# A change to a kernel

A Trainium2 kernel in raw Bass. Each change is traced through the code before it is run; then its result is given, and at the end why.

## The inputs

From the reference program:

~~~python
kernel_name = 'mk_vit_tower_cls_d1_tok_img1024_r4_4debcc'
~~~

The reference program's inputs, by name, type and shape:

~~~text
x: float32 [4, 1, 512, 256]
cls_tok: float32 [1, 1, 256]
L0_tok_w_qkv: float32 [768, 256]
L0_tok_b_qkv: float32 [768]
L0_tok_w_out: float32 [256, 256]
L0_tok_b_out: float32 [256]
L0_attn_Wq: float32 [256, 256]
L0_attn_Wk: float32 [256, 256]
L0_attn_Wv: float32 [256, 256]
L0_attn_Wo: float32 [256, 256]
L0_attn_gn_weight: float32 [256]
L0_attn_gn_bias: float32 [256]
L0_ffn_U1: float32 [256, 64]
L0_ffn_V1: float32 [64, 1024]
L0_ffn_b1: float32 [1024]
L0_ffn_U2: float32 [1024, 64]
L0_ffn_V2: float32 [64, 256]
L0_ffn_b2: float32 [256]
~~~

## The kernel

This version passes the check below. Parts that the changes do not touch are left out, as marked.

~~~python
from contextlib import ExitStack
import concourse.bass as bass
from concourse import mybir
ALU = mybir.AluOpType
ACT = mybir.ActivationFunctionType
F32 = mybir.dt.float32
BF16 = mybir.dt.bfloat16
AX = mybir.AxisListType.X
B, S, D = 4, 512, 256
P = 128
QT = S // P
KC = D // P
NH, HD = 16, 16
HG = 4
NG = NH // HG
STEPS = NH * QT
GS = HG * QT
HH = NH // 2
PARTS = 6
KR = PARTS * HD
KM = KR + 2
Q_PART = [0, 0, 1, 1, 0, 2]
K_PART = [0, 1, 0, 1, 2, 0]
RH, RD = 8, 32
RQ = 4
RANK, FF = 64, 1024
FT = FF // P
EPS = 1e-5
AHEAD = 20
PV_LAG = 3
FRONT = [("wq", KC * D), ("wk", KC * D), ("wv", KC * D), ("qbias", KC), ("kbias", KC), ("vbias", D), ("ident", P)]
REST = [("wout", KC * D), ("bout", D), ("rwq", KC * D), ("rwk", KC * D), ("rwv", KC * D), ("rwo", KC * D),
        ("gq", KC * S), ("gk", KC * S), ("causal", P), ("blocks", P), ("headmean", P), ("gnw", KC), ("gnb", KC),
        ("u1", KC * P), ("b1", FT), ("u2", FT * RANK), ("v2", D), ("b2", D)]
AT = {
    "FQ0": 10, "FK0": 10, "FQ1": 14, "FK1": 14, "FV0": 22, "FV1": 22,
    "VT0": 6, "VT1": 6, "OP0": 8, "OP1": 8, "HT0": 13, "HT1": 13, "RQ0": 16, "RQ1": 16, "RK0": 17, "RK1": 17,
    "RV0": 18, "RV1": 18, "KT0": 21, "KT1": 21, "KV0": 23, "KV1": 23,
    "RA0": 26, "RA1": 29, "GM": 33, "GV": 35, "WO0": 38, "WO1": 38, "HU0": 45, "HU1": 45, "U1": 48,
    "H0": 53, "H1": 53, "H2": 53, "H3": 53, "H4": 53, "H5": 53, "H6": 53, "H7": 53, "U2": 54, "V0": 57, "V1": 57,
}
FRONT_STAGES = ("FQ0", "FK0", "FQ1", "FK1", "FV0", "FV1", "SQ0", "SK0", "SQ1", "SK1")
BESIDE = {"SQ0": 11, "SK0": 12, "SQ1": 15, "SK1": 16, "LA": 9, "SS": 24, "GZ": 36, "LB": 39}
CHUNKS = [("A0", "A1"), ("Y0", "A2", "Y1", "A3"), ("Y2", "Y3")]
CLS_START = {30: "C0", 35: "C1", 36: "C2", 41: "C3", 46: "C4"}
CLS_END = {"CW": 39, "CT": 46, "CU": 47, "CH": 53, "CQ": 55, "CV": 58}
def stages(it):
    out = []
    for t in range(STEPS):
        step = STEPS * it + t
        if it == 0 and t in CLS_START:
            out.append((t, CLS_START[t], 0))
        if step >= GS + 4 and (step - GS - 4) % GS == 0 and (step - GS - 4) // GS < B * NG:
            out.append((t, "NR", (step - GS - 4) // GS))
        for name, at in (*AT.items(), *BESIDE.items()):
            if at != t:
                continue
            if name in FRONT_STAGES:
                if 0 <= it + 1 < B:
                    out.append((t, name, it + 1))
            elif 0 <= it - 1 < B and name not in ("RA0", "RA1"):
                out.append((t, name, it - 1))
        for ft in range(2):
            if 0 <= it - 1 < B and 0 <= t - AT[f"RA{ft}"] < len(CHUNKS):
                out += [(t, f"{n[0]}{ft}{n[1]}", it - 1) for n in CHUNKS[t - AT[f"RA{ft}"]]]
        if it == B:
            out += [(t, name, 0) for name, at in CLS_END.items() if at == t]
        if (step + 4) % GS == 0 and 0 <= (step + 4) // GS < B * NG:
            out.append((t, "MT", (step + 4) // GS))
    return out
def repeat(ap, axis, n):
    shape = list(ap.shape)
    shape[axis] = n
    return ap.broadcast_to(shape)
def offsets(pack):
    at, out = 0, {}
    for name, n in pack:
        out[name] = slice(at, at + n)
        at += n
    return out, at
def vit_tower(nc, xt, front, rest, v1, cls, out):
    foff, fcols = offsets(FRONT)
    roff, rcols = offsets(REST)
    use = {}
    for it in range(-1, B + 1):
        for _, name, b in stages(it):
            key = (name[:2], b) if name[0] == "Y" else (name, b)
            if key not in use and name not in BESIDE:
                use[key] = (len(use) % 3, len(use) // 3)
    with ExitStack() as ctx:
        def sb(name, shape, dt=F32):
            return ctx.enter_context(nc.sbuf_tensor(name, shape, dt))
        def sem(name):
            return ctx.enter_context(nc.semaphore(name))
        fpack = sb("fpack", [P, fcols])
        rpack = sb("rpack", [P, rcols])
        def w(name, split=None):
            ap = fpack[:, foff[name]] if name in foff else rpack[:, roff[name]]
            return ap.rearrange("p (a b) -> p a b", a=split) if split else ap
        wq, wk, wv = w("wq", KC), w("wk", KC), w("wv", KC)
        wout, rwq, rwk, rwv, rwo = w("wout", KC), w("rwq", KC), w("rwk", KC), w("rwv", KC), w("rwo", KC)
        gq, gk = w("gq", KC), w("gk", KC)
        u1, u2 = w("u1", KC), w("u2", FT)
        ident = w("ident")
        identb = sb("identb", [P, P], BF16)
        v1p = sb("v1p", [P, 3, FF], BF16)
# ... lines 107 to 116 left out
        mrows = sb("mrows", [2 * GS, P], BF16)
        oT = sb("oT", [P, S])
        rsum = sb("rsum", [P, QT, HG])
        vals = sb("vals", [P, QT, D])
        h = sb("h", [P, QT, D])
        hn = sb("hn", [P, QT, D])
        hT = sb("hT", [P, KC, S])
        bst = sb("bst", [P, QT, 6])
        mv = sb("mv", [P, QT, 2])
        rstd = sb("rstd", [P, QT])
        mhalf = sb("mhalf", [P, QT])
        hbias = sb("hbias", [P, 2, KC])
        qblk = sb("qblk", [P, KC, RQ, S])
        state = sb("state", [P, KC, 4, P])
        zc = sb("zc", [P, KC, B])
        gst = sb("gst", [P, KC, 2, 6])
        gmv = sb("gmv", [P, KC, 2])
        gmu = sb("gmu", [P, KC])
        gd = sb("gd", [P, KC])
        gvar = sb("gvar", [P, KC])
        grs = sb("grs", [P, KC])
        gscale = sb("gscale", [P, KC])
        gshift = sb("gshift", [P, KC])
        pA = sb("pA", [P, S], BF16)
        pB = sb("pB", [P, S], BF16)
        pr = sb("pr", [P, S])
        qT = pr
        hid = sb("hid", [P, FT, S])
        v1f = hid[:, 2:4, :].rearrange("p a b -> p (a b)")
        rqT, rkT = hid[:, 0:2, :], hid[:, 2:4, :]
        rv = hid[:, 4:6, :].rearrange("p a (c n) -> p (a c) n", n=D)
        ktok = hid[:, 6:8, :].rearrange("p a (c n) -> p (a c) n", n=D)
        amask = qkf[:, :, :].rearrange("p a (j n) -> p a j n", j=RQ)
        y = sb("y", [P, KC, S + 1])
        kvm = y[:, :, 0:3 * P].rearrange("p f (c n) -> p f c n", c=3)
        z = sb("z", [P, KC, S + 1])
        vT = z[:, :, 0:S]
        clsrow = sb("clsrow", [B, D])
        crow = sb("crow", [B, 4, D])
        cst = sb("cst", [B, 6])
        cmv = sb("cmv", [B, 4])
        cT = sb("cT", [P, 2, KC, B])
        one = sb("one", [P, 1])
        cP = sb("cP", [P, B])
        cA = sb("cA", [P, 2, B], BF16)
        chid = sb("chid", [P, FT, B])
        cQ = sb("cQ", [P, B])
        st_ps = ctx.enter_context(nc.psum_tensor("st_ps", [P, 2, S], F32))
        mx_ps = ctx.enter_context(nc.psum_tensor("mx_ps", [P, 2, S], F32))
        pv_ps = ctx.enter_context(nc.psum_tensor("pv_ps", [P, S], F32))
        ps = [ctx.enter_context(nc.psum_tensor(f"ps{i}", [P, S], F32)) for i in range(3)]
        front_in, rest_in, cls_in = sem("front_in"), sem("rest_in"), sem("cls_in")
        x_in = sem("x_in")
        full = [sem(f"full{i}") for i in range(3)]
        drained = [sem(f"drained{i}") for i in range(3)]
        max_full, max_done = sem("max_full"), sem("max_done")
        st_full, exp_done = sem("st_full"), sem("exp_done")
        pv_done, o_ready = sem("pv_done"), sem("o_ready")
        m_split, m_rows = sem("m_split"), sem("m_rows")
        qk_parts = sem("qk_parts")
        rep = [sem("rep0"), sem("rep1")]
        v_half = sem("v_half")
        ln_stats, ln_rstd, ln_done = sem("ln_stats"), sem("ln_rstd"), sem("ln_done")
        hb_done = sem("hb_done")
        qblk_in = sem("qblk_in")
        states = sem("states")
        y_chunk = sem("y_chunk")
        g_mean, g_dev, g_rstd, z_done, zc_done = sem("g_mean"), sem("g_dev"), sem("g_rstd"), sem("z_done"), sem("zc_done")
        p_rest, p_parts = sem("p_rest"), sem("p_parts")
        out_done = sem("out_done")
        consts, vconst = sem("consts"), sem("vconst")
        ones_done, zeros_done = sem("ones_done"), sem("zeros_done")
        c_hn, c_rstd, c_row, c_gelu, c_out, c_var = (sem("c_hn"), sem("c_rstd"), sem("c_row"), sem("c_gelu"),
                                                       sem("c_out"), sem("c_var"))
        c_cp = sem("c_cp")
        v_chain, p_chain = sem("v_chain"), sem("p_chain")
        def bank(key):
            return ps[use[key][0]]
        def wait_full(eng, key):
            i, n = use[key]
            eng.wait_ge(full[i], n + 1)
        def wait_drained(eng, key):
            i, n = use[key]
            eng.wait_ge(drained[i], n + 1)
        def wait_free(pe, key):
            i, n = use[key]
            if n:
                pe.wait_ge(drained[i], n)
        def inc_full(ins, key):
            ins.then_inc(full[use[key][0]], 1)
        def inc_drained(ins, key):
            ins.then_inc(drained[use[key][0]], 1)
        vcount, pcount = [0], [0]
        def vlink(ins):
            vcount[0] += 1
            ins.then_inc(v_chain, 1)
            nc.vector.wait_ge(v_chain, vcount[0])
        def plink(ins):
            pcount[0] += 1
            ins.then_inc(p_chain, 1)
            nc.gpsimd.wait_ge(p_chain, pcount[0])
        walk = [(it, t, STEPS * it + t, [(n, b) for u, n, b in stages(it) if u == t])
                for it in range(-1, B + 1) for t in range(STEPS)]
        block = ctx.enter_context(nc.Block())
        @block.sync
        def _(sp):
            sp.dma_start(fpack[:, :], front).then_inc(front_in, 16)
            sp.dma_start(xT[:, :, :], xt[0]).then_inc(x_in, 16)
            sp.dma_start(clsrow[:, :], cls).then_inc(cls_in, 16)
            sp.dma_start(rpack[:, :], rest).then_inc(rest_in, 16)
            sp.dma_start(v1f, v1).then_inc(rest_in, 16)
            for it, t, step, todo in walk:
                for half in range(2):
                    b = it + 1 - half
                    if not (t == (32 if half == 0 else 0) and 0 <= b < B):
                        continue
                    if b:
                        sp.wait_ge(st_full, STEPS * b - (STEPS // 2 if half == 0 else 0))
                    for i, (dst, part) in enumerate(((qr, Q_PART), (kr, K_PART))):
                        sp.wait_ge(qk_parts, 4 * b + 2 * half + i + 1)
                        for g in range(PARTS):
                            sp.dma_start(dst[HD * g:HD * (g + 1), HH * half:HH * (half + 1), :],
                                         split[:, i, part[g], half, :]).then_inc(rep[half], 16)
                for name, b in todo:
                    if name == "MT":
                        wait_drained(sp, (name, b))
                        if b >= NG:
                            sp.wait_ge(st_full, GS * (b - NG + 1))
                        g = b % NG
                        for i in range(2):
                            sp.dma_start(qr[KR + i:KR + i + 1, HG * g:HG * (g + 1), :],
                                         mrows[GS * i:GS * (i + 1), :]).then_inc(m_rows, 16)
                    if name == "FV1" and b + 1 < B:
                        wait_full(sp, (name, b))
                        sp.dma_start(xT[:, :, :], xt[b + 1]).then_inc(x_in, 16)
                    if name == "RQ1":
                        wait_drained(sp, ("RQ0", b))
                        wait_drained(sp, ("RQ1", b))
                        sp.wait_ge(zeros_done, 1)
                        if b:
                            wait_full(sp, ("A13", b - 1))
                        for j in range(RQ):
                            sp.dma_start(qblk[RD * j:RD * (j + 1), :, j, :],
                                         rqT[RD * j:RD * (j + 1), :, :]).then_inc(qblk_in, 16)
                    if name in ("V0", "V1"):
                        i = int(name[1])
                        wait_drained(sp, (name, b))
                        sp.dma_start(out[b, 1 + i * 2 * P:1 + (i + 1) * 2 * P, :].rearrange("(a p) n -> p a n", p=P),
                                     hn[:, 2 * i:2 * i + 2, :]).then_inc(out_done, 16)
                    if name == "CV":
                        sp.wait_ge(c_out, 1)
                        sp.dma_start(out[:, 0, :], crow[:, 2, :]).then_inc(out_done, 16)
            sp.wait_ge(out_done, 16 * (2 * B + 1))
        @block.tensor
        def _(pe):
            def mm(o, a, b, start, stop, check=False):
                return nc.tensor.matmul(o, a, b, start=start, stop=stop, skip_group_check=check)
            def tokens_out(key, lhs, weights, i):
                o = bank(key)
                for a in range(2):
                    for k in range(KC):
                        last = mm(o[:, a * D:(a + 1) * D], lhs[:, k, (2 * i + a) * P:(2 * i + a + 1) * P],
                                  weights[:, k, :], k == 0, k == KC - 1)
                inc_full(last, key)
            def features_out(key, weights, rhs, ft):
                o = bank(key)
                for k in range(KC):
                    last = mm(o[:, :], weights[:, k, ft * P:(ft + 1) * P], rhs[:, k, :], k == 0, k == KC - 1)
                inc_full(last, key)
            def transposes(keys, src, ready=None, before=0):
                for q in range(QT):
                    if ready:
                        pe.wait_ge(ready, before + q + 1)
                    for ft in range(KC):
                        if q == 0:
                            wait_free(pe, keys[ft])
                        last = nc.tensor.transpose(bank(keys[ft])[:, q * P:(q + 1) * P],
                                                   src[:, q, ft * P:(ft + 1) * P], ident)
                        if q == QT - 1:
                            inc_full(last, keys[ft])
            def stage(name, b):
                key = (name[:2], b) if name[0] == "Y" else (name, b)
                if name in ("VT1", "HT1", "HU1") or name in BESIDE:
                    return
                if name in ("VT0", "HT0", "HU0"):
                    keys = [(name[:2] + str(ft), b) for ft in range(KC)]
                    if name == "VT0":
                        wait_drained(pe, ("NR", NG * b + NG - 1))
                        transposes(keys, vals)
                    else:
                        transposes(keys, hn, ln_done, QT * (2 * b + (name == "HU0")))
                    return
                if name[0] != "Y" or name[2] == "0":
                    wait_free(pe, key)
                o = bank(key)
                if name == "MT":
                    pe.wait_ge(m_split, b + 1)
                    pe.wait_ge(consts, 3)
                    inc_full(nc.tensor.transpose(o[:, 0:P // 2].bitcast(BF16)[0:2 * GS, :],
                                                 mparts[:, :, :].rearrange("p a b -> p (a b)"), identb[:, :]), key)
                elif name == "NR":
                    pe.wait_ge(o_ready, b + 1)
                    for q in range(QT):
                        last = nc.tensor.transpose(o[:, q * P:(q + 1) * P], oT[:, q * P:(q + 1) * P], ident)
                    inc_full(last, key)
                elif name in ("FQ0", "FQ1", "FK0", "FK1"):
                    if name == "FQ0":
                        pe.wait_ge(front_in, 16)
                        pe.wait_ge(x_in, 16 * (b + 1))
                    features_out(key, wq if name[1] == "Q" else wk, xT, int(name[2]))
                elif name in ("FV0", "FV1"):
                    tokens_out(key, xT, wv, int(name[2]))
                elif name in ("OP0", "OP1"):
                    if name == "OP0":
                        pe.wait_ge(rest_in, 32)
                        wait_drained(pe, ("VT0", b))
                        wait_drained(pe, ("VT1", b))
                    tokens_out(key, vT, wout, int(name[2]))
                elif name in ("RQ0", "RQ1", "RK0", "RK1"):
                    if name == "RQ0":
                        wait_drained(pe, ("HT0", b))
                        wait_drained(pe, ("HT1", b))
                    features_out(key, rwq if name[1] == "Q" else rwk, hT, int(name[2]))
                elif name in ("RV0", "RV1"):
                    tokens_out(key, hT, rwv, int(name[2]))
                elif name in ("KT0", "KT1"):
                    if name == "KT0":
                        wait_drained(pe, ("RK0", b))
                        wait_drained(pe, ("RK1", b))
                    for a, c in enumerate(range(2) if name == "KT0" else range(2, 3)):
                        for ft in range(KC):
                            last = nc.tensor.transpose(o[:, a * D + ft * P:a * D + (ft + 1) * P],
                                                       rkT[:, ft, c * P:(c + 1) * P], ident)
                    inc_full(last, key)
                elif name in ("KV0", "KV1"):
                    ft = int(name[2])
                    if ft == 0:
                        for n in ("RV0", "RV1", "KT0", "KT1"):
                            wait_drained(pe, (n, b))
                    for c in range(3):
                        last = mm(o[:, c * P:(c + 1) * P], ktok[:, c, ft * P:(ft + 1) * P],
                                  rv[:, c, ft * P:(ft + 1) * P], True, True)
                    inc_full(last, key)
                elif name[0] == "A":
                    ft, c = int(name[1]), int(name[2])
                    if name == "A00":
                        pe.wait_ge(qblk_in, 64 * (b + 1))
                    inc_full(mm(o[:, :], rkT[:, ft, c * P:(c + 1) * P], qblk[:, ft, :, c * P:(c + 1) * P], True, True), key)
                elif name[0] == "Y":
                    ft, c = int(name[1]), int(name[2])
                    if name == "Y00":
                        pe.wait_ge(states, b + 1)
                    at = slice(c * P, (c + 1) * P)
                    mm(o[:, at], state[:, ft, c, :], rqT[:, ft, at], True, False, True)
                    wait_drained(pe, (f"A{ft}{c}", b))
                    for j in range(RQ):
                        last = mm(o[RD * j:RD * (j + 1), at], rv[:, c, ft * P + RD * j:ft * P + RD * (j + 1)],
                                  amask[:, c % 2, j, :], False, True, True)
                    if c == 3:
                        inc_full(last, key)
                    else:
                        last.then_inc(y_chunk, 1)
                elif name == "GM":
# ... lines 380 to 388 left out
                elif name == "U1":
                    wait_drained(pe, ("HU0", b))
                    wait_drained(pe, ("HU1", b))
                    features_out(key, u1, hT, 0)
                elif name[0] == "H" and name[1].isdigit():
                    f = int(name[1])
                    if f == 0:
# ... lines 396 to 419 left out
                elif name == "C1":
                    wait_drained(pe, ("C0", 0))
                    pe.wait_ge(rest_in, 32)
                    for ft in range(KC):
                        for k in range(KC):
# ... lines 425 to 448 left out
                elif name == "CT":
                    pe.wait_ge(c_hn, 2)
                    for k in range(KC):
                        last = mm(o[:, k * B:(k + 1) * B], crow[0:B, 0, k * P:(k + 1) * P], w("ident")[0:B, 0:B], True, True)
                    inc_full(last, key)
                elif name == "CU":
# ... lines 455 to 473 left out
                elif name == "CV":
                    wait_drained(pe, ("CQ", 0))
                    inc_full(mm(o[0:B, 0:D], cQ[:, :], w("v2"), True, True), key)
                else:
                    raise ValueError(name)
            for it, t, step, todo in walk:
                m = step + AHEAD
                if 0 <= m < B * STEPS:
                    head, q = m % STEPS // QT, m % QT
# ... lines 483 to 486 left out
                    mm(mx_ps[:, m % 2, :], qr[0:KR, head, q * P:(q + 1) * P], kr[0:KR, head, :], True, True)\
                        .then_inc(max_full, 1)
                if 0 <= step < B * STEPS:
                    n, kt, j = step // GS, step % GS // HG, step % HG
                    head = HG * (n % NG) + j
                    if step % GS == 0:
                        pe.wait_ge(m_rows, 32 * (n + 1))
                        pe.wait_ge(ones_done, 1)
                    if step >= 2:
                        pe.wait_ge(exp_done, step - 1)
                    mm(st_ps[:, step % 2, :], kr[:, head, kt * P:(kt + 1) * P], qr[:, head, :], True, True)\
                        .then_inc(st_full, 1)
                last_exp = step - PV_LAG
                if 0 <= last_exp < B * STEPS and last_exp % HG == HG - 1:
                    n, kt = last_exp // GS, last_exp % GS // HG
                    pe.wait_ge(exp_done, last_exp + 1)
                    if kt == 0 and n % (NG // 2) == 0:
                        pe.wait_ge(v_half, n // (NG // 2) + 1)
                    if kt == 0 and n:
                        pe.wait_ge(o_ready, n)
                    for j in range(HG):
# ... lines 508 to 513 left out
        def _(act):
            def stage(name, b):
                key = (name, b)
                if name in ("FQ0", "FQ1", "FK0", "FK1"):
                    wait_full(act, key)
                    i, half = int(name[1] == "K"), int(name[2])
                    if 4 * b + 2 * half:
                        act.wait_ge(qk_parts, 4 * b + 2 * half - 1 + i)
                    if name == "FQ0" and b == 0:
                        act.wait_ge(consts, 3)
                    inc_drained(nc.scalar.activation(qkf[:, i, :], bank(key)[:, :], ACT.Identity,
                                                     bias=hbias[:, i, half:half + 1], scale=0.5), key)
                elif name in ("VT0", "VT1"):
                    wait_full(act, key)
# ... lines 528 to 543 left out
                elif name in ("KT0", "KT1"):
                    wait_full(act, key)
                    if b:
                        wait_full(act, ("KV1", b - 1))
                    c, n = (0, 2) if name == "KT0" else (2, 1)
                    inc_drained(nc.scalar.copy(ktok[:, c:c + n, :].rearrange("p a b -> p (a b)"), bank(key)[:, 0:n * D]), key)
                elif name in ("Y03", "Y13"):
# ... lines 551 to 555 left out
                    inc_drained(nc.scalar.copy(y[:, ft, 0:S], bank((name[:2], b))[:, :]), (name[:2], b))
                elif name[0] == "H" and name[1].isdigit():
                    f = int(name[1])
                    wait_full(act, key)
# ... lines 560 to 566 left out
                elif name == "CH":
                    wait_drained(act, key)
                    nc.scalar.activation(chid[:, :, :], chid[:, :, :], ACT.Gelu_apprx_tanh).then_inc(c_gelu, 1)
            for it, t, step, todo in walk:
                if 0 <= step < B * STEPS:
                    n, kt, j = step // GS, step % GS // HG, step % HG
                    act.wait_ge(st_full, step + 1)
                    if n and j == 0:
                        act.wait_ge(pv_done, QT * (n - 1) + kt + 1)
                    nc.scalar.activation(probs[:, kt, j, :], st_ps[:, step % 2, :], ACT.Exp).then_inc(exp_done, 1)
                n = (step - PV_LAG) // GS
                if 0 <= n < B * NG and (step - PV_LAG) % GS == GS - 1:
                    act.wait_ge(pv_done, QT * (n + 1))
                    if n:
# ... lines 581 to 585 left out
        def _(dve):
            dve.wait_ge(front_in, 16)
            nc.vector.tensor_copy(identb[:, :], ident).then_inc(consts, 1)
            for i, name in enumerate(("qbias", "kbias")):
                nc.vector.tensor_scalar(hbias[:, i, :], w(name), 0.5, None, ALU.mult).then_inc(consts, 1)
            def row_stats(src, n):
                vlink(nc.vector.bn_stats(cst[0:n, :], src))
                vlink(nc.vector.bn_aggr(cmv[0:n, 0:2], cst[0:n, :]))
                nc.vector.tensor_scalar(cmv[0:n, 2:3], cmv[0:n, 1:2], EPS, None, ALU.add).then_inc(c_var, 1)
            def row_norm(src, n, count):
                dve.wait_ge(c_rstd, count)
                nc.vector.tensor_scalar(crow[0:n, 0, :], src, cmv[0:n, 0:1], cmv[0:n, 3:4],
                                        ALU.subtract, ALU.mult).then_inc(c_hn, 1)
            def class_norm():
                dve.wait_ge(cls_in, 16)
                row_stats(clsrow[0:1, :], 1)
                row_norm(clsrow[0:1, :], 1, 1)
            def v1_parts():
                rest_of_v1 = hid[:, 4:6, :].rearrange("p a b -> p (a b)")
                dve.wait_ge(rest_in, 32)
                vlink(nc.vector.tensor_copy(v1p[:, 0, :], v1f))
                vlink(nc.vector.tensor_tensor(rest_of_v1, v1f, v1p[:, 0, :], ALU.subtract))
                vlink(nc.vector.tensor_copy(v1p[:, 1, :], rest_of_v1))
                vlink(nc.vector.tensor_tensor(v1p[0:64, 2, :], rest_of_v1[0:64, :], v1p[0:64, 1, :], ALU.subtract))
                vlink(nc.vector.tensor_copy(v1p[64:128, 2, :], v1p[64:128, 0, :]))
            def layer_norm_stats(key, i):
                wait_drained(dve, key)
                for q in (2 * i, 2 * i + 1):
                    nc.vector.bn_stats(bst[:, q, :], h[:, q, :]).then_inc(v_chain, 1)
                vcount[0] += 2
                dve.wait_ge(v_chain, vcount[0])
                for q in (2 * i, 2 * i + 1):
                    nc.vector.bn_aggr(mv[:, q, :], bst[:, q, :]).then_inc(v_chain, 1)
                vcount[0] += 2
                dve.wait_ge(v_chain, vcount[0])
                nc.vector.tensor_scalar(rstd[:, 2 * i:2 * i + 2], mv[:, 2 * i:2 * i + 2, 1], EPS, None,
                                        ALU.add).then_inc(ln_stats, 1)
            def layer_norm(n, i):
                dve.wait_ge(ln_rstd, 2 * n + i + 1)
                for q in (2 * i, 2 * i + 1):
                    nc.vector.tensor_scalar(hn[:, q, :], h[:, q, :], mv[:, q, 0:1], rstd[:, q:q + 1],
                                            ALU.subtract, ALU.mult).then_inc(ln_done, 1)
            def stage(name, b):
                key = (name, b)
                if name in ("SQ0", "SK0", "SQ1", "SK1"):
                    i, half = int(name[1] == "K"), int(name[2])
                    wait_drained(dve, ("F" + name[1:], b))
                    if b:
                        dve.wait_ge(rep[half], 16 * 2 * PARTS * b)
                    vlink(nc.vector.tensor_copy(split[:, i, 0, half, :], qkf[:, i, :]))
                    vlink(nc.vector.tensor_tensor(qkf[:, i, :], qkf[:, i, :], split[:, i, 0, half, :], ALU.subtract))
                    vlink(nc.vector.tensor_copy(split[:, i, 1, half, :], qkf[:, i, :]))
                    nc.vector.tensor_tensor(split[:, i, 2, half, :], qkf[:, i, :], split[:, i, 1, half, :],
                                            ALU.subtract).then_inc(qk_parts, 1)
                elif name in ("FV0", "FV1"):
                    wait_full(dve, key)
                    if b:
                        dve.wait_ge(v_half, 2 * b)
                    i = int(name[2])
                    vb = repeat(w("vbias").rearrange("p (a n) -> p a n", a=1), 1, 2)
                    inc_drained(nc.vector.tensor_tensor(vstage[:, 2 * i:2 * i + 2, :],
                                                        bank(key)[:, :].rearrange("p (a n) -> p a n", a=2), vb, ALU.add), key)
                elif name == "MT":
                    wait_full(dve, key)
                    if b:
                        dve.wait_ge(m_rows, 32 * b)
                    inc_drained(nc.vector.tensor_copy(mrows[:, :], bank(key)[:, 0:P // 2].bitcast(BF16)[0:2 * GS, :]), key)
                elif name == "NR":
                    wait_full(dve, key)
                    g = b % NG
                    if b:
                        wait_drained(dve, ("NR", b - 1))
                    if g == 0 and b:
                        wait_full(dve, ("VT1", b // NG - 1))
                    o = bank(key)[:, :].rearrange("p (q j c) -> p q j c", q=QT, j=HG)
                    vlink(nc.vector.reciprocal(rsum[:, :, :], o[:, :, :, HD]))
                    r = repeat(rsum[:, :, :].rearrange("p q (j a) -> p q j a", a=1), 3, HD)
                    dst = vals[:, :, HG * HD * g:HG * HD * (g + 1)].rearrange("p q (j c) -> p q j c", j=HG)
                    inc_drained(nc.vector.tensor_tensor(dst, o[:, :, :, 0:HD], r, ALU.mult), key)
                elif name in ("OP0", "OP1"):
                    wait_full(dve, key)
                    i = int(name[2])
                    if b:
                        wait_drained(dve, ("V1", b - 1))
                        wait_drained(dve, ("V0", b - 1))
                    bb = repeat(w("bout").rearrange("p (a n) -> p a n", a=1), 1, 2)
                    inc_drained(nc.vector.tensor_tensor(h[:, 2 * i:2 * i + 2, :],
                                                        bank(key)[:, :].rearrange("p (a n) -> p a n", a=2), bb, ALU.add), key)
                    if b:
                        dve.wait_ge(ln_done, QT * 2 * b)
                    layer_norm_stats(key, i)
                elif name == "LA":
                    if b:
                        dve.wait_ge(out_done, 32 * b)
                    layer_norm(2 * b, 0)
                    layer_norm(2 * b, 1)
                elif name in ("HT1", "HU1"):
                    wait_full(dve, key)
                    if name[1] == "U":
                        wait_full(dve, ("RV1", b))
                    elif b:
                        wait_full(dve, ("U1", b - 1))
                    inc_drained(nc.vector.tensor_copy(hT[:, 1, :], bank(key)[:, :]), key)
                elif name in ("RQ0", "RQ1", "RK0", "RK1"):
                    wait_full(dve, key)
                    ft = int(name[2])
                    if b:
                        wait_full(dve, ("Y1", b - 1))
                        dve.wait_ge(qblk_in, 64 * b)
                        if name[1] == "K":
                            wait_full(dve, ("A13", b - 1))
                    table, dst = (gq, rqT) if name[1] == "Q" else (gk, rkT)
                    inc_drained(nc.vector.tensor_tensor(dst[:, ft, :], bank(key)[:, :], table[:, ft, :], ALU.mult), key)
                elif name in ("KV0", "KV1"):
# ... lines 700 to 707 left out
                elif name == "SS":
                    for n in ("KV0", "KV1"):
                        wait_drained(dve, (n, b))
                    if b:
                        wait_full(dve, ("Y1", b - 1))
                    else:
                        wait_drained(dve, ("C3", 0))
                    for c in range(3):
                        ins = nc.vector.tensor_tensor(state[:, :, c + 1, :], state[:, :, c, :], kvm[:, :, c, :], ALU.add)
                        if c < 2:
                            vlink(ins)
                        else:
                            ins.then_inc(states, 1)
                elif name[0] == "A":
# ... lines 722 to 725 left out
                    elif ft:
                        wait_full(dve, ("Y0", b))
                    else:
                        dve.wait_ge(qk_parts, 4 * min(b + 3, B))
                        if b:
# ... lines 731 to 735 left out
                elif name in ("Y03", "Y13"):
                    ft = int(name[1])
                    wait_drained(dve, (name[:2], b))
                    if b == 0 and ft == 0:
                        wait_drained(dve, ("C4", 0))
                    if b:
                        dve.wait_ge(g_dev, b)
                    half = (S + 2) // 2
                    nc.vector.bn_stats(gst[:, ft, 0, :], y[:, ft, 0:half]).then_inc(v_chain, 1)
                    nc.vector.bn_stats(gst[:, ft, 1, :], y[:, ft, half:S + 1]).then_inc(v_chain, 1)
                    vcount[0] += 2
                    dve.wait_ge(v_chain, vcount[0])
                    last = nc.vector.bn_aggr(gmv[:, ft, :], gst[:, ft, :, :].rearrange("p a b -> p (a b)"))
                    if ft:
                        last.then_inc(g_mean, 1)
                    else:
                        vlink(last)
                elif name == "GM":
# ... lines 754 to 763 left out
                elif name == "GV":
                    wait_full(dve, key)
                    dve.wait_ge(g_dev, b + 1)
                    inc_drained(nc.vector.tensor_scalar(gvar[:, :], bank(key)[:, 0:KC], EPS, None, ALU.add), key)
                elif name == "GZ":
                    dve.wait_ge(g_rstd, b + 1)
# ... lines 770 to 855 left out
                elif name == "CV":
                    wait_full(dve, key)
                    vlink(nc.vector.tensor_tensor(crow[:, 1, :], bank(key)[0:B, 0:D], crow[:, 3, :], ALU.add))
                    nc.vector.tensor_tensor(crow[:, 2, :], crow[:, 1, :], w("b2")[0:B, :], ALU.add).then_inc(c_out, 1)
            for it, t, step, todo in walk:
                m = step + AHEAD
                if 0 <= m < B * STEPS:
                    n = m // GS
                    dve.wait_ge(max_full, m + 1)
                    if n >= 2 and m % GS == 0:
                        dve.wait_ge(m_split, n - 1)
                    nc.vector.tensor_reduce(negmax[:, n % 2, m % GS:m % GS + 1], mx_ps[:, m % 2, :], AX, ALU.max,
                                            negate=True).then_inc(max_done, 1)
                    if m % GS == GS - 1:
# ... lines 870 to 873 left out
                        nc.vector.tensor_tensor(mparts[:, 1, :], negmax[:, n % 2, :], mparts[:, 0, :],
                                                ALU.subtract).then_inc(m_split, 1)
                if step == 25:
                    class_norm()
                if step == 50:
                    v1_parts()
                for name, b in todo:
                    stage(name, b)
        @block.gpsimd
        def _(pool):
            nc.gpsimd.memset(kr[KR:KM, :, :], 1.0).then_inc(ones_done, 1)
            pool.wait_ge(ones_done, 1)
            nc.gpsimd.memset(mhalf[:, :], -0.5).then_inc(p_chain, 1)
            nc.gpsimd.memset(one[:, :], 1.0).then_inc(p_chain, 1)
            pcount[0] += 2
            nc.gpsimd.memset(vaug[:, :, :, HD:32], 0.0).then_inc(vconst, 1)
            pool.wait_ge(vconst, 1)
            nc.gpsimd.memset(vaug[:, :, :, HD:HD + 1], 1.0).then_inc(vconst, 1)
            nc.gpsimd.memset(qblk[:, :, :, :], 0.0).then_inc(zeros_done, 1)
            def class_rstd(n, count):
                pool.wait_ge(c_var, count)
                pool.wait_ge(p_chain, 2)
                nc.gpsimd.tensor_tensor(cmv[0:n, 3:4], cmv[0:n, 2:3], mhalf[0:n, 0:1], ALU.pow).then_inc(c_rstd, 1)
            def layer_norm_rstd(n, i):
                pool.wait_ge(ln_stats, 2 * n + i + 1)
                at = slice(2 * i, 2 * i + 2)
                nc.gpsimd.tensor_tensor(rstd[:, at], rstd[:, at], mhalf[:, at], ALU.pow).then_inc(ln_rstd, 1)
            for it, t, step, todo in walk:
                if step == 25:
                    class_rstd(1, 1)
                for half in range(2):
                    b = it + 1 - half
                    if t == (40 if half == 0 else 4) and 0 <= b < B:
                        wait_drained(pool, ("FV0", b))
                        wait_drained(pool, ("FV1", b))
                        pool.wait_ge(vconst, 2)
                        if b:
                            pool.wait_ge(pv_done, QT * (NG * b - (NG // 2 if half == 0 else 0)))
                        heads = slice(HH * half, HH * (half + 1))
                        nc.gpsimd.tensor_scalar(vaug[:, :, heads, 0:HD],
                                                vstage[:, :, HH * HD * half:HH * HD * (half + 1)]
                                                .rearrange("p q (h d) -> p q h d", d=HD), 1.0, None, ALU.mult)\
                            .then_inc(v_half, 1)
                for name, b in todo:
                    if name in ("OP0", "OP1"):
                        layer_norm_rstd(2 * b, int(name[2]))
                    elif name == "GV":
                        wait_drained(pool, ("GV", b))
                        if b:
                            pool.wait_ge(z_done, KC * b)
                        nc.gpsimd.tensor_tensor(grs[:, :], gvar[:, :], mhalf[:, 0:KC], ALU.pow).then_inc(g_rstd, 1)
                        pool.wait_ge(z_done, KC * (b + 1))
                        nc.gpsimd.tensor_scalar(zc[:, :, b], z[:, :, S], 1.0, None, ALU.mult).then_inc(zc_done, 1)
                    elif name == "WO0":
                        layer_norm_rstd(2 * b + 1, 0)
                    elif name == "WO1":
                        layer_norm_rstd(2 * b + 1, 1)
                        pool.wait_ge(ln_done, QT * (2 * b + 2))
                        bb = repeat(w("b2").rearrange("p (a n) -> p a n", a=1), 1, QT)
                        nc.gpsimd.tensor_tensor(h[:, :, :], h[:, :, :], bb, ALU.add).then_inc(hb_done, 1)
                    elif name == "CW":
                        class_rstd(B, 2)
def kernel(**inputs):
# ... lines 937 to 941 left out
    def tiles(m):
        return np.ascontiguousarray(m.reshape(-1, P, m.shape[1]).transpose(1, 0, 2)).reshape(P, -1)
    def column(v):
        return np.ascontiguousarray(v.reshape(-1, P).T)
    def everywhere(v):
        return np.broadcast_to(v, (P, v.size))
    wqkv = a["L0_tok_w_qkv"].reshape(2, HH, 3, HD, D)
    bqkv = a["L0_tok_b_qkv"].reshape(2, HH, 3, HD)
    pick = lambda i: (wqkv[:, :, i].transpose(0, 2, 1, 3).reshape(D, D).T, bqkv[:, :, i].transpose(0, 2, 1).reshape(D))
    (wq, bq), (wk, bk) = pick(0), pick(1)
    wv, bv = wqkv[:, :, 2].reshape(D, D).T, bqkv[:, :, 2].reshape(D)
    v = {
        "wq": tiles(wq), "wk": tiles(wk), "wv": tiles(wv), "qbias": column(bq), "kbias": column(bk),
        "vbias": everywhere(bv), "ident": np.eye(P, dtype=f32),
        "wout": tiles(a["L0_tok_w_out"].T), "bout": everywhere(a["L0_tok_b_out"]),
        "rwq": tiles(a["L0_attn_Wq"].T), "rwk": tiles(a["L0_attn_Wk"].T), "rwv": tiles(a["L0_attn_Wv"].T),
# ... lines 958 to 962 left out
    pos = np.arange(1, S + 1)
    power = np.repeat(decay, RD)[:, None] ** pos[None]
    v["gq"], v["gk"] = tiles(power.astype(f32)), tiles((1 / power).astype(f32))
    i = np.arange(P)
    v["causal"] = (i[:, None] <= i[None]).astype(f32)
    v["blocks"] = (i[:, None] // RD == i[None] // RD).astype(f32)
    v["headmean"] = v["blocks"] * f32(1 / RD)
    arrays = {
        "xt": np.ascontiguousarray(a["x"].reshape(B, S, KC, P).transpose(0, 3, 2, 1)),
        "front": np.concatenate([v[n] for n, _ in FRONT], axis=1),
        "rest": np.concatenate([v[n] for n, _ in REST], axis=1),
        "v1": np.concatenate([a["L0_ffn_V1"]] * 2),
        "cls": np.ascontiguousarray(np.broadcast_to(a["cls_tok"].reshape(1, D), (B, D))),
    }
    nc = bacc.Bacc("TRN2", target_bir_lowering=False, num_devices=1)
    args = [nc.dram_tensor(n, m.shape, mybir.dt.from_np(m.dtype), kind="ExternalInput").ap() for n, m in arrays.items()]
    out = nc.dram_tensor("out_0_dram", (B, S + 1, D), F32, kind="ExternalOutput").ap()
# ... lines 980 to 982 left out
~~~

## The check

Each version is built for the chip and then run in the instruction-level simulator with its race detector on. The run must end, and the outputs must be finite and agree with the reference within bounds. A version can fail by a data race, a semaphore race, a deadlock, NaN or inf, wrong values, a read of memory that it has not written, or a refusal by the build. The simulator fills memory that was never written with NaN and refuses most reads of bytes that still belong to an earlier tile. The race detector takes semaphore waits and drains, with what follows from them, as order. Queue order serves between TensorE's matmuls and transposes, except in the row-tile case below; on another engine it does not order a compute instruction's write after an earlier compute instruction's read, whatever the distance. It also counts as data races, when nothing orders them, two engines on one PSUM bank and 32-partition quadrant, reads included; two matmuls from different row tiles of one tiling mode into one bank and quadrant; and two Pool instructions in which different Q7 cores both read or both write the same 16 partitions, the cores being counted from each operand's start partition. A wait on an engine's compute instruction covers its earlier compute instructions. Most reads of SBUF or PSUM bytes last written under another tensor's name are refused, padding included.

## Change 1, to the kernel above

~~~diff
--- before.py
+++ after.py
@@ -28,7 +28,7 @@
 EPS = 1e-5
 AHEAD = 20
 PV_LAG = 3
-FRONT = [("wq", KC * D), ("wk", KC * D), ("wv", KC * D), ("qbias", KC), ("kbias", KC), ("vbias", D), ("ident", P)]
+FRONT = [("wq", KC * D), ("wk", KC * D), ("qbias", KC), ("kbias", KC), ("ident", P), ("vbias", D), ("wv", KC * D)]
 REST = [("wout", KC * D), ("bout", D), ("rwq", KC * D), ("rwk", KC * D), ("rwv", KC * D), ("rwo", KC * D),
         ("gq", KC * S), ("gk", KC * S), ("causal", P), ("blocks", P), ("headmean", P), ("gnw", KC), ("gnb", KC),
         ("u1", KC * P), ("b1", FT), ("u2", FT * RANK), ("v2", D), ("b2", D)]
@@ -39,6 +39,7 @@
     "RA0": 26, "RA1": 29, "GM": 33, "GV": 35, "WO0": 38, "WO1": 38, "HU0": 45, "HU1": 45, "U1": 48,
     "H0": 53, "H1": 53, "H2": 53, "H3": 53, "H4": 53, "H5": 53, "H6": 53, "H7": 53, "U2": 54, "V0": 57, "V1": 57,
 }
+REP, REP_FIRST = (32, 0), (20, None)
 FRONT_STAGES = ("FQ0", "FK0", "FQ1", "FK1", "FV0", "FV1", "SQ0", "SK0", "SQ1", "SK1")
 BESIDE = {"SQ0": 11, "SK0": 12, "SQ1": 15, "SK1": 16, "LA": 9, "SS": 24, "GZ": 36, "LB": 39}
 CHUNKS = [("A0", "A1"), ("Y0", "A2", "Y1", "A3"), ("Y2", "Y3")]
@@ -220,15 +221,15 @@
         block = ctx.enter_context(nc.Block())
         @block.sync
         def _(sp):
-            sp.dma_start(fpack[:, :], front).then_inc(front_in, 16)
+            first = foff["vbias"].start
+            sp.dma_start(fpack[:, 0:first], front[:, 0:first]).then_inc(front_in, 16)
             sp.dma_start(xT[:, :, :], xt[0]).then_inc(x_in, 16)
+            sp.dma_start(fpack[:, first:], front[:, first:]).then_inc(front_in, 16)
             sp.dma_start(clsrow[:, :], cls).then_inc(cls_in, 16)
-            sp.dma_start(rpack[:, :], rest).then_inc(rest_in, 16)
-            sp.dma_start(v1f, v1).then_inc(rest_in, 16)
             for it, t, step, todo in walk:
                 for half in range(2):
                     b = it + 1 - half
-                    if not (t == (32 if half == 0 else 0) and 0 <= b < B):
+                    if not (t == (REP_FIRST if step < 0 else REP)[half] and 0 <= b < B):
                         continue
                     if b:
                         sp.wait_ge(st_full, STEPS * b - (STEPS // 2 if half == 0 else 0))
@@ -237,6 +238,9 @@
                         for g in range(PARTS):
                             sp.dma_start(dst[HD * g:HD * (g + 1), HH * half:HH * (half + 1), :],
                                          split[:, i, part[g], half, :]).then_inc(rep[half], 16)
+                if step == 1:
+                    sp.dma_start(rpack[:, :], rest).then_inc(rest_in, 16)
+                    sp.dma_start(v1f, v1).then_inc(rest_in, 16)
                 for name, b in todo:
                     if name == "MT":
                         wait_drained(sp, (name, b))
@@ -325,6 +329,7 @@
                         pe.wait_ge(x_in, 16 * (b + 1))
                     features_out(key, wq if name[1] == "Q" else wk, xT, int(name[2]))
                 elif name in ("FV0", "FV1"):
+                    pe.wait_ge(front_in, 32)
                     tokens_out(key, xT, wv, int(name[2]))
                 elif name in ("OP0", "OP1"):
                     if name == "OP0":
@@ -639,6 +644,7 @@
                                             ALU.subtract).then_inc(qk_parts, 1)
                 elif name in ("FV0", "FV1"):
                     wait_full(dve, key)
+                    dve.wait_ge(front_in, 32)
                     if b:
                         dve.wait_ge(v_half, 2 * b)
                     i = int(name[2])
~~~

### Trace

**Step 1. The diff, hunk by hunk.**
- `FRONT`: new column order in `fpack` and in host array `front`. Widths: wq 512, wk 512, qbias 2, kbias 2, ident 128, vbias 256, wv 512.
- `REP, REP_FIRST`: new constants, the walk positions at which SP issues the replication DMAs into `qr`/`kr`.
- SP prologue: one `fpack` load becomes two, both raising `front_in` by 16, with the `xT` load issued between them. The `rpack` and `v1f` loads leave the prologue.
- SP condition: t=20 for half 0 while step < 0, otherwise (32, 0).
- SP at `step == 1`: the `rpack` and `v1f` loads, each raising `rest_in` by 16.
- PE, FV0/FV1: added `pe.wait_ge(front_in, 32)`.
- DVE, FV0/FV1: added `dve.wait_ge(front_in, 32)`.

**Step 2. Column layout.** `offsets(FRONT)` gives wq 0–512, wk 512–1024, qbias 1024–1026, kbias 1026–1028, ident 1028–1156, vbias 1156–1412, wv 1412–1924. So `first` = 1156. The first DMA covers wq, wk, both biases and ident. The second covers vbias and wv. Both sides use the same slices, and the host builds the array with `[v[n] for n, _ in FRONT]`, so host and kernel order agree. The total of 1924 columns is unchanged. Slicing `front[:, 0:first]` gives 128 rows with a contiguous last dimension, legal for a DMA from SP. All `fpack` users go through `foff`, so no index is stale.

**Step 3. Who waits on `front_in`, and for what value?** Printed increments:
- `sp.dma_start(fpack[:, 0:first], front[:, 0:first]).then_inc(front_in, 16)`
- `sp.dma_start(fpack[:, first:], front[:, first:]).then_inc(front_in, 16)`

Printed waits:
- PE at FQ0: `pe.wait_ge(front_in, 16)`, for b = 0..3.
- DVE at its start: `dve.wait_ge(front_in, 16)`, then `tensor_copy(identb[:, :], ident)` and the two `hbias` computations.
- PE and DVE at FV0/FV1: 32, the new lines.

Question: can value 16 be reached before the first load has wholly landed? SP issues the first load, the `xT` load and the second load back to back. No `sp.wait_ge` stands between them, so both `fpack` loads can be in flight together. Each raises the semaphore engine by engine as its shares land. With 128 partitions on both sides, k = 16, so each DMA contributes sixteen separate +1 writes.

One possible order: engines 0–13 finish the first load, giving 14. Engines 0 and 1 then also finish their shares of the second load, giving 16. Engines 14 and 15 have still not landed their parts of the first. The wait for 16 passes while partitions 92–95 and 124–127, for example, hold no wq, wk or ident.

Does issue on one queue exclude this? The Trainium skill's DMA page says completion is not FIFO per issuing engine. It also says that with two DMAs in flight on one semaphore, a wait for the first's count can pass on the second's early completions. It asks for one semaphore per in-flight slot. Ring order holds only inside each SDMA engine, and nothing orders the sixteen engines against each other.

So the waits for 16 can be met by different increments. This suspicion does not close.

**Step 4. Does another wait shield those readers?** PE at FQ0 also has `pe.wait_ge(x_in, 16 * (b + 1))`. That covers the `xT` load. Per engine, the increment is a strongly ordered write, so full `x_in` might imply earlier writes on those engines; but that does not make the `front_in` wait itself unambiguous. DVE has no such second wait. Its first instruction after `dve.wait_ge(front_in, 16)` reads `ident`, then `qbias` and `kbias`. Nothing else stands between the second load's increments and that wait, so the fault stands on DVE whatever holds for PE.

**Step 5. Is the pattern unlike the other DMA semaphores?** `rest_in` also takes two 16s, but every printed wait asks for 32, the total. `x_in`'s second load is issued only after `wait_full(sp, (name, b))` on FV1, which follows PE's wait for the first. For `m_rows`, DVE waits 32*b before filling `mrows` again, so the next pair is not in flight. For `rep`, the printed wait is 16 * 2 * PARTS * b, a full set, before `split` is rewritten. Those counts are totals of what can be in flight. `front_in` at 16 is now a partial count, which is new.

**Step 6. The new waits for 32.** 32 is the sum of both loads, so reaching it requires all increments. PE reads `wv` only in `tokens_out` after it. DVE reads `vbias` after its own wait. These two lines are sound, and later trips (b = 1..3) pass at once because nothing clears the semaphore.

**Step 7. Replication timing.** At it = -1, t = 20 gives b = 0, half 0; SP waits `qk_parts` 1, then 2. DVE makes those at SQ0 (t = 11) and SK0 (t = 12), needing FQ0 and FK0 from t = 10, none of which needs SP beyond the prologue. Half 1 at it = -1 would have b = -1, so `None` drops nothing. At it = 0, t = 0 serves half 1 of b = 0 with `qk_parts` 3 and 4, made at t = 15 and 16. At t = 32, half 0 of b = 1 has the old position. At it = 3, half 0 would need b = 4, excluded. FV1 at t = 22 comes after t = 20 on SP and waits there for PE. No cycle appears.

**Step 8. The late rest loads.** SP reaches step 1 after MT for b = 0 at step -4, which needs maxima and `consts`, not `rest_in`. Printed waiters are C1 at step 35, `v1_parts` at step 50 and OP0 at it = 1; all wait for 32. `v1f` aliases `hid[:, 2:4, :]`, whose `rkT` writes come at it = 1, after OP0's wait. C0 and other stages are partly left out; the verdict does not rest on them. No hang follows from the printed lines.

**Step 9. Weighing.** Layout, replication, late loads and the waits for 32 hold. The fault is the pair of unordered loads on `front_in` with waits for 16 on DVE and PE. It is present on every schedule as an ambiguity, since nothing orders the second load's increments after those waits. It is met at the very start, at DVE's first wait. Stale or unwritten bytes in `ident` would be its consequence on some timings only. The expected report is a semaphore race on `front_in`.

Verdict before the run: it fails with a semaphore race (chance of passing: 5 in 100).

### Result

The version failed with a semaphore race.

~~~text
SemaphoreRace: DVE (I-3884) waits for semaphore $100 front_in >= 16, which can be met by SP (I-52) (incremented it to 16) and also by SP (I-54) (incremented it to 32): on hardware the wait may pass after either.
~~~

## Trying a fix

Steps 3 and 4 found this: I-52 and I-54 are SP's two `fpack` loads, and I-3884 is DVE's first `front_in` wait for 16. The repair needs a separate semaphore for the second load, which also mends PE's wait at FQ0 and keeps the split.

~~~diff
--- before.py
+++ after.py
@@ -169,4 +169,5 @@
         front_in, rest_in, cls_in = sem("front_in"), sem("rest_in"), sem("cls_in")
         x_in = sem("x_in")
+        wv_in = sem("wv_in")
         full = [sem(f"full{i}") for i in range(3)]
         drained = [sem(f"drained{i}") for i in range(3)]
@@ -225,5 +226,5 @@
             sp.dma_start(fpack[:, 0:first], front[:, 0:first]).then_inc(front_in, 16)
             sp.dma_start(xT[:, :, :], xt[0]).then_inc(x_in, 16)
-            sp.dma_start(fpack[:, first:], front[:, first:]).then_inc(front_in, 16)
+            sp.dma_start(fpack[:, first:], front[:, first:]).then_inc(wv_in, 16)
             sp.dma_start(clsrow[:, :], cls).then_inc(cls_in, 16)
             for it, t, step, todo in walk:
@@ -330,5 +331,5 @@
                     features_out(key, wq if name[1] == "Q" else wk, xT, int(name[2]))
                 elif name in ("FV0", "FV1"):
-                    pe.wait_ge(front_in, 32)
+                    pe.wait_ge(wv_in, 16)
                     tokens_out(key, xT, wv, int(name[2]))
                 elif name in ("OP0", "OP1"):
@@ -645,5 +646,5 @@
                 elif name in ("FV0", "FV1"):
                     wait_full(dve, key)
-                    dve.wait_ge(front_in, 32)
+                    dve.wait_ge(wv_in, 16)
                     if b:
                         dve.wait_ge(v_half, 2 * b)
~~~

Each of `front_in` and `wv_in` now receives 16 from one load only, so every wait for 16 covers all of that load. The slices are disjoint, and both FV0/FV1 readers wait on `wv_in` before `wv` or `vbias`. One semaphore is added. The remaining risk is a left-out reader or wait that depended on the early rest loads or on the old replication position; the printed `rest_in` waits all ask for 32, so this weighs little. Chance of passing: 90 in 100.

The patched version passed the check.

The run confirms that separate semaphores end the report; the patched version was not run on a chip. The patch cures the fault and gives up neither the split nor the overlap of the loads. "The repair needs a separate semaphore" is too strong: an SP wait for 16 between the loads would order them too, at the cost of that overlap. PE's half was not tested alone. No other place shows in the printed code.

## Why change 1 failed

A semaphore that two DMAs in flight share does not tell at a partial count whose increments made it up; the Trainium skill's DMA page asks for one semaphore per in-flight slot. In the original kernel a single load raised `front_in`, so 16 was its whole count. On a chip DVE could read `ident`, `qbias` or `kbias` before they land (not run); that page reports stale partitions from the same arithmetic.

The trace in hindsight. Step 3 decided it, with two unordered loads on `front_in`, a wait for half their sum and the 14 + 2 count. Step 4 rightly kept the fault on DVE, which the message names. Step 8 left C0 and other stages open, because their lines are partly left out; the patched version keeps the late `rest_in` loads and the new replication times, which bears out Steps 7 and 8 in the simulator only.

To carry over. When several DMAs raise one semaphore, as after a split, check each wait for less than their sum: the increments that it does not count must be ordered after the wait or after the increments that it counts. Where they are not, give each load that is waited for alone a semaphore of its own, or add a wait that makes that order.
